# A change to a kernel

A Trainium2 kernel in raw Bass. Each change is traced through the code before it is run; then its result is given, and at the end why.

## The inputs

From the reference program:

~~~python
kernel_name = 'mk_xattn_seq_d4_seqx_r8_cc8a64'
~~~

The reference program's inputs, by name, type and shape:

~~~text
x: float32 [2, 512, 128]
ctx_1024: float32 [2, 77, 128]
L0_xattn_ln1_g: float32 [128]
L0_xattn_ln1_b: float32 [128]
L0_xattn_ln2_g: float32 [128]
L0_xattn_ln2_b: float32 [128]
L0_xattn_ln3_g: float32 [128]
L0_xattn_ln3_b: float32 [128]
L0_xattn_a1_wq: float32 [128, 128]
L0_xattn_a1_wk: float32 [128, 128]
L0_xattn_a1_wv: float32 [128, 128]
L0_xattn_a1_wo: float32 [128, 128]
L0_xattn_a1_bo: float32 [128]
L0_xattn_a2_wq: float32 [128, 128]
L0_xattn_a2_wk: float32 [128, 128]
L0_xattn_a2_wv: float32 [128, 128]
L0_xattn_a2_wo: float32 [128, 128]
L0_xattn_a2_bo: float32 [128]
L0_xattn_ff_w1: float32 [128, 1024]
L0_xattn_ff_b1: float32 [1024]
L0_xattn_ff_w2: float32 [512, 128]
L0_xattn_ff_b2: float32 [128]
L0_xattn_d_q1: float32 [1]
L0_xattn_d_k1: float32 [1]
L0_xattn_d_v1: float32 [1]
L0_xattn_d_w1: float32 [1]
L0_xattn_d_q2: float32 [1]
L0_xattn_d_k2: float32 [1]
L0_xattn_d_v2: float32 [1]
L0_xattn_d_w2: float32 [1]
L1_xattn_Wq: float32 [128, 128]
L1_xattn_bq: float32 [128]
L1_xattn_Wk: float32 [128, 128]
L1_xattn_bk: float32 [128]
L1_xattn_Wv: float32 [128, 128]
L1_xattn_bv: float32 [128]
L1_xattn_Wo: float32 [128, 128]
L1_xattn_ln_gamma: float32 [128]
L1_xattn_ln_beta: float32 [128]
L2_xattn_sa_wq: float32 [128, 128]
L2_xattn_sa_wk: float32 [128, 128]
L2_xattn_sa_wv: float32 [128, 128]
L2_xattn_sa_wo: float32 [128, 128]
L2_xattn_ca_wq: float32 [128, 128]
L2_xattn_ca_wk: float32 [128, 128]
L2_xattn_ca_wv: float32 [128, 128]
L2_xattn_ca_wo: float32 [128, 128]
L2_xattn_ff_w1: float32 [512, 128]
L2_xattn_ff_b1: float32 [512]
L2_xattn_ff_w2: float32 [128, 512]
L2_xattn_ff_b2: float32 [128]
L2_xattn_ln1_g: float32 [128]
L2_xattn_ln1_b: float32 [128]
L2_xattn_ln2_g: float32 [128]
L2_xattn_ln2_b: float32 [128]
L2_xattn_ln3_g: float32 [128]
L2_xattn_ln3_b: float32 [128]
L3_xattn_Wq: float32 [128, 128]
L3_xattn_bq: float32 [128]
L3_xattn_Wk: float32 [128, 128]
L3_xattn_bk: float32 [128]
L3_xattn_Wv: float32 [128, 128]
L3_xattn_bv: float32 [128]
L3_xattn_gamma: float32 [128]
L3_xattn_beta: float32 [128]
~~~

## The kernel

This version passes the check below. Parts that the changes do not touch are left out, as marked.

~~~python
from contextlib import ExitStack
import concourse.bass as bass
from concourse import mybir
F32 = mybir.dt.float32
BF16 = mybir.dt.bfloat16
F16 = mybir.dt.float16
ALU = mybir.AluOpType
ACT = mybir.ActivationFunctionType
AX_X = mybir.AxisListType.X
P = 128
B = 2
SEQ = 512
CTX = 77
D = 128
QT = SEQ // P
NT = B * QT
H0, DH0 = 16, 8
FF0 = 512
FF2 = 512
PAD = 32
# ... lines 21 to 28 left out
COLS = ["L0_ln1_g", "L0_ln1_b", "L0_ln2_g", "L0_ln2_b", "L0_ln3_g", "L0_ln3_b",
        "L1_bq", "L1_bk", "L3_bq", "L3_bk"]
ROWS = ["L0_a1_bo", "L0_a2_bo", "L0_ff_b2", "L1_bv", "L1_ln_gamma", "L1_ln_beta",
        "L2_ln1_g", "L2_ln1_b", "L2_ln2_g", "L2_ln2_b", "L2_ln3_g", "L2_ln3_b", "L2_ff_b2",
        "L3_bv", "L3_gamma", "L3_beta"]
DELTAS = ["d_q1", "d_k1", "d_v1", "d_w1", "d_q2", "d_k2", "d_v2", "d_w2"]
class Signal:
    def __init__(self, sem, book, name):
        self.sem, self.book, self.name, self.count = sem, book, name, 0
    def tick(self, event, by=1):
        self.count += by
        self.book[(self.name, event)] = self.count
        return self.sem, by
    def at(self, event):
        return self.sem, self.book[self.name, event] if self.book.get("full") else 1
    def last(self):
        return self.sem, self.count
class Layer:
    def __init__(self, name, w, heads, self_attention, causal, scale, q_bias=None, k_bias=None, v_bias=None,
                 out=True):
        self.name, self.w, self.H, self.dh = name, w, heads, D // heads
        self.self_attention, self.causal, self.scale = self_attention, causal, scale
        self.q_bias, self.k_bias, self.v_bias, self.out = q_bias, k_bias, v_bias, out
        self.groups = heads // 4
        self.keys = SEQ if self_attention else CTX
        self.key_tiles = QT if self_attention else 1
        self.key_rows = min(self.keys, P)
        per = 2 if self_attention else 8
        self.units = [(t, list(range(h, h + per))) for h in range(0, heads, per) for t in range(QT)]
        self.tiles = [(g, k, j) for g in range(self.groups) for k in range(self.key_tiles) for j in range(4)]
A1 = Layer("a1", ("L0_a1_wq", "L0_a1_wk", "L0_a1_wv", "L0_a1_wo"), 16, True, False, 8 ** -0.5)
A2 = Layer("a2", ("L0_a2_wq", "L0_a2_wk", "L0_a2_wv", "L0_a2_wo"), 16, False, False, 8 ** -0.5)
# ... lines 61 to 66 left out
QUANT_LAYERS = [A1, A2]
DEBUG = False
def first_of(layers, L, b, steps):
    n = 0
    for M in layers:
        if M is L:
            return n + b * len(steps(M))
        n += B * len(steps(M))
# ... lines 75 to 79 left out
def weave(threads):
# ... lines 81 to 83 left out
    while live:
        i = min((t for t in live if t not in waiting), key=lambda t: (clock[t], t))
        step = next(threads[i], None)
        if step is None:
            live.discard(i)
        elif isinstance(step, tuple):
# ... lines 90 to 96 left out
            elif lock in holder:
# ... lines 98 to 102 left out
def build(nc, book, x, ctx_t, weights, ff1, ff2, ff2b, cols, bias_cols, rows, deltas, ident_c, selector_c,
          masks_c, head_mask_c, out):
    with ExitStack() as ctx:
# ... lines 106 to 109 left out
        def signal(name):
            return Signal(ctx.enter_context(nc.semaphore(name)), book, name)
        W = sb("W", [P, len(WEIGHTS), D])
        W1 = sb("W1", [P, 2 * FF0])
        W2 = sb("W2", [P, FF0 // P, D])
        W3 = sb("W3", [P, FF2])
        W4 = sb("W4", [P, FF2 // P, D])
        C = sb("C", [P, len(COLS)])
        BC = sb("BC", [P, 2 * FF0 // P + FF2 // P])
        R_ = sb("Rrows", [P, len(ROWS), D])
        DL = sb("DL", [P, len(DELTAS)])
        IDF = sb("IDF", [P, P])
        IDB = sb("IDB", [P, P], BF16)
        IDH = sb("IDH", [P, P], F16)
# ... lines 124 to 126 left out
        QS_ = sb("QSc", [P, 2, 8])
        HALF = sb("HALF", [P, 8])
        X = sb("X", [P, NT, D])
        N = sb("N", [P, NT, D])
        HT = sb("HT", [P, B, SEQ])
        CT = sb("CT", [P, B * CTX])
# ... lines 133 to 136 left out
        QI = sb("QI", [P, B, SEQ], BF16)
        KI = sb("KI", [P, B, SEQ], BF16)
        BIG = sb("BIG", [P, B, H0, SEQ], BF16)
        BIG2 = sb("BIG2", [P, B, H0, SEQ], BF16)
        KBD = BIG
        KBC = sb("KBC", [P, B, H0, CTX], BF16)
        VI = sb("VI", [P, B, QT, D], BF16)
        VC = sb("VC", [P, B, D], BF16)
        NR = 3
        MX = sb("MX", [P, NR, 8])
        NM0 = sb("NM0", [P, NR, 8])
        Z = sb("Z", [P, NR, 8])
        RZ = sb("RZ", [P, NR, 8])
        RW = sb("RW", [P, NR, 8])
        EB = sb("EB", [P, 8, SEQ])
        E = EB[:, 0:2 * NR, :].rearrange("p (r i) c -> p r i c", i=2)
        PQ = sb("PQ", [P, NR, 2, SEQ], F16)
        PT = sb("PT", [P, 2, 2 * SEQ], BF16)
        OT = sb("OT", [P, B, SEQ])
# ... lines 156 to 159 left out
        KS = BIG2
        QS = BIG
        V1 = sb("V1", [P, B, QT, H0, PAD])
# ... lines 163 to 165 left out
        MT = sb("MT", [P, B, SEQ], BF16)
        OP = sb("OP", [P, B, 4, SEQ])
        RD = sb("RD", [P, NT, H0])
        GE = EB[:, 6:8, :]
        AG = OP
        RB = [psum(f"RB{i}", [P, 2, SEQ]) for i in range(2)]
        TB = [psum(f"TB{i}", [P, SEQ]) for i in range(2)]
        PV = psum("PVb", [P, SEQ])
# ... lines 174 to 181 stand in the diff
        stored = signal("stored")
        rows_transposed = signal("rows_transposed")
        projected = signal("projected")
        scores_ready = signal("scores_ready")
        probs_transposed = signal("probs_transposed")
        values_summed = signal("values_summed")
        output_projected = signal("output_projected")
# ... lines 189 to 202 left out
        maxima_ready = signal("maxima_ready")
        reciprocal_ready = signal("reciprocal_ready")
        probs_taken = signal("probs_taken")
        attention_rows = signal("attention_rows")
        split_begun = signal("split_begun")
        parts_ready = signal("parts_ready")
        values_ready = signal("values_ready")
        row_maxima_ready = signal("row_maxima_ready")
        shift_parts_ready = signal("shift_parts_ready")
        hidden_taken = signal("hidden_taken")
# ... lines 213 to 225 stand in the diff
        padding_set = signal("padding_set")
        padding_zeroed = signal("padding_zeroed")
        def col(name):
            i = COLS.index(name)
            return C[:, i:i + 1]
        def row(name, tiles):
            i = ROWS.index(name)
            return R_[:, i:i + 1, :].to_broadcast([P, tiles, D])
        def weight(name):
            return W[:, WEIGHTS.index(name), :]
        def tiles_of(b):
# ... lines 237 to 242 stand in the diff
        def whole_thread(b, f):
            yield from f.start(b)
            yield from f.pre_norm("ln1", b)
            yield from f.quantised_attention(A1, 0, b)
            yield from f.output(A1, b, "L0_a1_bo")
            yield from f.pre_norm("ln2", b)
            yield from f.quantised_attention(A2, 1, b)
            yield from f.output(A2, b, "L0_a2_bo")
# ... lines 251 to 265 left out
            yield from f.output(CA, b, None)
            yield from f.post_norm(CA.name, b, "L2_ln2_g", "L2_ln2_b", "std")
            yield from f.mlp("ff2", b, False)
            yield from f.post_norm("ff2n", b, "L2_ln3_g", "L2_ln3_b", "std")
            yield from f.queries(L3, b, "ff2n")
            yield from f.float_attention(L3, b)
            yield from f.post_norm(L3.name, b, "L3_gamma", "L3_beta", 1e-6)
# ... lines 273 to 300 stand in the diff
                dram, dst = parts_dram[w, L.name, b], QS if w == "q" else KS
                n = SEQ if w == "q" else L.keys
                sp.wait_ge(*parts_ready.at((w, L.name, b)))
                sp.dma_start(dram[:, :, 0:n].rearrange("t p c -> p t c"), PARTS[:, i, :, 0:n]).then_inc(
                    *parts_in_dram[w, b].tick(L.name, 16))
                if w == "q" and L is L1:
                    sp.wait_ge(*stack_cleared.at(b))
                if w == "k" and L is L1:
                    sp.wait_ge(*constants_set.at("all"))
                sp.wait_ge(*parts_in_dram[w, b].at(L.name))
                for block_no, part in enumerate(Q_PARTS if w == "q" else K_PARTS):
                    src = dram[part, :, 0:n].rearrange("(h d) c -> d h c", d=L.dh)
                    sp.dma_start(dst[block_no * L.dh:(block_no + 1) * L.dh, b, 0:L.H, 0:n], src).then_inc(
# ... lines 314 to 330 left out
            def output(L, b, bias):
# ... lines 332 to 350 left out
            def float_attention(L, b):
# ... lines 352 to 361 left out
                for pair in range(QT // 2):
                    yield T_RETURN
            def post_norm(name, b, gamma, beta, kind):
                yield T_STATS
                yield T_ROOT
                if name == L3.name:
                    out_v = out.rearrange("(t p) d -> p t d", p=P)
                    nc.sync.wait_ge(*residual_ready.at((name, b)))
                    nc.sync.dma_start(out_v[:, tiles_of(b), :], X[:, tiles_of(b), :]).then_inc(
                        *stored.tick("all", 16))
                yield T_SCALE
        @block.sync
        def _(sp):
            weave([whole_thread(b, Sync) for b in range(B)])
            sp.wait_ge(*stored.at("all"))
        class Tensor:
            mb_read = None
            rb_read = [None, None]
            rb_turn = 0
            tb_read = [None, None]
# ... lines 382 to 389 stand in the diff
                    pe.wait_ge(*Tensor.mb_read)
                for t in range(QT):
                    last = pe.transpose(MB[:, t * P:(t + 1) * P], src[:, b * QT + t, :], IDF[:, :])
                last.then_inc(*rows_transposed.tick((name, b)))
                Tensor.mb_read = rows_taken.at((name, b))
            def pre_norm(name, b):
                yield T_STATS
# ... lines 397 to 401 left out
            def project(what, L, b, src, width, reader):
                pe = nc.tensor
                pe.wait_ge(*Tensor.mb_read)
                pe.matmul(MB[:, 0:width], weight(L.w["qk".index(what)]), src, start=True, stop=True).then_inc(
                    *projected.tick((what, L.name, b)))
                Tensor.mb_read = reader
            def project_values(L, b, reader):
                pe = nc.tensor
                pe.wait_ge(*Tensor.mb_read)
                if L.self_attention:
                    for t in range(QT):
                        last = pe.matmul(MB[:, t * P:(t + 1) * P], HT[:, b, t * P:(t + 1) * P], weight(L.w[2]),
                                         start=True, stop=True)
                else:
                    last = pe.matmul(MB[0:CTX, 0:D], CT[:, b * CTX:(b + 1) * CTX], weight(L.w[2]), start=True,
                                     stop=True)
                last.then_inc(*projected.tick(("v", L.name, b)))
# ... lines 419 to 426 stand in the diff
                Tensor.project("k", L, b, src, L.keys, quantised.at(("k", L.name, b)))
                yield T_PROJECT
                yield T_SPREAD
                Tensor.project("q", L, b, HT[:, b, :], SEQ, quantised.at(("q", L.name, b)))
                yield T_PROJECT
                Tensor.project_values(L, b, quantised.at(("v", L.name, b)))
                yield T_PROJECT
                yield TAKE, "passes"
                yield TAKE, "row passes"
                base, count = unit_base(L, b), len(L.units)
                pe.wait_ge(*keys_spread.at((L.name, b)))
                pe.wait_ge(*quantised.at(("v", L.name, b)))
                for u in range(count + 4):
# ... lines 440 to 456 stand in the diff
                        if Tensor.tb_read[g % 2]:
                            pe.wait_ge(*Tensor.tb_read[g % 2])
                        th = TB[g % 2][:, :].bitcast(F16)
                        width = P if L.self_attention else CTX
                        for i in range(2):
                            for j in range(4):
                                m = 4 * i + j
                                last = pe.transpose(th[0:L.key_rows, m * P:(m + 1) * P],
                                                    PQ[:, g % NR, i, j * width:(j + 1) * width], IDH[:, :])
                        last.then_inc(*probs_transposed.tick(g))
                        Tensor.tb_read[g % 2] = probs_taken.at(g)
                    if u >= 4:
                        g = base + u - 4
                        t, heads = L.units[u - 4]
# ... lines 471 to 474 left out
                        for m, h in enumerate(heads):
                            o = PV[:, t * P + h * DH0:t * P + (h + 1) * DH0]
                            if L.self_attention:
                                for j in range(QT):
                                    c = (QT * m + j) * P
                                    last = pe.matmul(o, ptv[:, c:c + P], VI[:, b, j, h * DH0:(h + 1) * DH0],
                                                     start=(j == 0), stop=(j == QT - 1))
                            else:
                                last = pe.matmul(o, ptv[0:CTX, m * P:(m + 1) * P],
                                                 VC[0:CTX, b, h * DH0:(h + 1) * DH0], start=True, stop=True)
# ... lines 485 to 489 left out
            def output(L, b, bias):
# ... lines 491 to 496 left out
                for t in range(QT):
# ... lines 498 to 502 left out
            def mlp(name, b, gated):
                pe = nc.tensor
                w1, w2 = (W1, W2) if gated else (W3, W4)
                if not gated:
                    pe.wait_ge(*residual_ready.at((CA.name, b)))
                    Tensor.transpose_rows("ff2_x", b, X)
                yield TAKE, "passes"
                pe.wait_ge(*rows_taken.at(("ln3" if gated else "ff2_x", b)))
                for c in range(4):
                    slot = c % 2
                    if Tensor.tb_read[slot]:
                        pe.wait_ge(*Tensor.tb_read[slot])
# ... lines 515 to 518 left out
                    pe.matmul(TB[slot][:, :], w1[:, c * P:(c + 1) * P], HT[:, b, :], start=True,
                              stop=True).then_inc(*hidden_ready.tick((name, b, c)))
                    Tensor.tb_read[slot] = hidden_taken.at((name, b, c))
# ... lines 522 to 525 left out
                for t in range(QT):
# ... lines 527 to 532 left out
            def keys_values(L, b):
                src = HT[:, b, :] if L.self_attention else CT[:, b * CTX:(b + 1) * CTX]
                Tensor.project("k", L, b, src, L.keys, split_begun.at(("k", L.name, b)))
# ... lines 536 to 538 left out
            def queries(L, b, source):
                nc.tensor.wait_ge(*residual_ready.at((source, b)))
                Tensor.transpose_rows(L.name + "_x", b, X)
# ... lines 542 to 548 left out
            def score_tile(L, b, n):
# ... lines 550 to 554 left out
                slot = gn % 2
                pe.wait_ge(*Tensor.tb_read[slot])
                o = TB[slot][0:kn, lo:SEQ]
                pe.matmul(o, KS[:, b, h, k * P:k * P + kn], QS[:, b, h, lo:SEQ], start=True, stop=False)
                last = pe.matmul(o, SEL[:, h, 0:kn], MT[:, b, lo:SEQ], start=False, stop=not L.causal)
                if L.causal:
                    last = pe.matmul(TB[slot][0:kn, lo:lo + P], IDB[:, 0:kn], MASK[:, 1, :], start=False, stop=True)
                last.then_inc(*shifted_scores_ready.tick(gn))
                Tensor.tb_read[slot] = tile_exp_ready.at(gn)
            def value_tile(L, b, n):
# ... lines 565 to 572 left out
                pe.matmul(PV[PAD * j:PAD * (j + 1), lo:SEQ], V1[:, b, k, 4 * g + j, :], EB[:, gn % 8, lo:SEQ],
                          start=(k == 0), stop=(k == L.key_tiles - 1), skip_group_check=True).then_inc(
                    *values_added.tick(gn))
            def float_attention(L, b):
# ... lines 577 to 580 left out
                for u, (t, heads) in enumerate(L.units):
                    slot = Tensor.rb_turn = 1 - Tensor.rb_turn
                    pe.wait_ge(*Tensor.rb_read[slot])
                    for m, h in enumerate(heads):
                        q = QS[:, b, h, t * P:(t + 1) * P]
                        if L.self_attention:
                            w = (t + 1) * P
                            pe.matmul(RB[slot][:, m, 0:w], q, KS[:, b, h, 0:w], start=True, stop=False)
                            last = pe.matmul(RB[slot][:, m, t * P:w], IDB[:, :], MASK[:, 0, :], start=False,
                                             stop=True)
                        else:
                            o = RB[slot][:, m // 4, (m % 4) * CTX:(m % 4 + 1) * CTX]
                            masked = L.causal and t == 0
                            last = pe.matmul(o, q, KS[:, b, h, 0:CTX], start=True, stop=not masked)
                            if masked:
                                last = pe.matmul(o, IDB[:, :], MASK[:, 0, 0:CTX], start=False, stop=True)
                    last.then_inc(*row_scores_ready.tick((L.name, b, u)))
                    Tensor.rb_read[slot] = row_maxima_ready.at((L.name, b, u))
# ... lines 599 to 604 left out
                for t in range(QT):
                    last = pe.transpose(mb[:, t * P:(t + 1) * P], SP[:, b * QT + t, :], IDB[:, :])
# ... lines 607 to 621 left out
                for pair in range(QT // 2):
                    slot = Tensor.rb_turn = 1 - Tensor.rb_turn
                    pe.wait_ge(*Tensor.rb_read[slot])
                    for i in range(2):
                        t = 2 * pair + i
                        for g in range(L.groups):
                            last = pe.transpose(RB[slot][:, i, g * P:(g + 1) * P], OP[:, b, g, t * P:(t + 1) * P],
                                                IDF[:, :])
                    last.then_inc(*rows_returned.tick((L.name, b, pair)))
                    Tensor.rb_read[slot] = attention_rows.at((L.name, b, pair))
# ... lines 632 to 635 left out
                yield T_SCALE
        @block.tensor
        def _(pe):
            weave([whole_thread(b, Tensor) for b in range(B)])
        class Vector:
            parts_left = {}
            rb_turn = 0
# ... lines 643 to 649 stand in the diff
                        dve.reciprocal(s[:, 0:4], d)
                        dve.tensor_tensor(s[:, 6:7], d[:, 2:3], d[:, 3:4], ALU.mult)
                        dve.tensor_tensor(s[:, 4:5], d[:, 0:1], d[:, 1:2], ALU.mult).then_inc(*dve_link.tick(0))
                        dve.wait_ge(*dve_link.last())
                        dve.tensor_scalar(s[:, 4:5], s[:, 4:5], A1.scale, None, ALU.mult).then_inc(*dve_link.tick(0))
# ... lines 655 to 663 stand in the diff
                    last = dve.bn_stats(ST[:, t, :], X[:, t, :])
                last.then_inc(*dve_link.tick(0))
                dve.wait_ge(*dve_link.last())
                for t in range(b * QT, (b + 1) * QT):
                    last = dve.bn_aggr(MV[:, t, :], ST[:, t, :])
                last.then_inc(*dve_link.tick(0))
                dve.wait_ge(*dve_link.last())
                ts = tiles_of(b)
                var = MV[:, ts, 1:2].rearrange("p t o -> p (t o)")
                if kind == "std":
                    dve.tensor_scalar(VE[:, ts], var, D / (D - 1.0), None, ALU.mult).then_inc(
                        *variance_ready.tick((name, b)))
                else:
                    dve.tensor_scalar(VE[:, ts], var, kind, None, ALU.add).then_inc(*variance_ready.tick((name, b)))
            def scale_rows(b):
                dve = nc.vector
                for t in range(b * QT, (b + 1) * QT):
                    last = dve.tensor_scalar(N[:, t, :], X[:, t, :], MV[:, t, 0:1], RS[:, t:t + 1], ALU.subtract,
# ... lines 682 to 687 stand in the diff
                nc.vector.wait_ge(*root_ready.at((name, b)))
                Vector.scale_rows(b).then_inc(*rows_normalised.tick((name, b)))
                yield T_SCALE
                yield T_TAKE
            def post_norm(name, b, gamma, beta, kind):
                dve, ts = nc.vector, tiles_of(b)
                if name == L3.name:
                    dve.tensor_tensor(X[:, ts, :], X[:, ts, :], N[:, ts, :], ALU.add).then_inc(*dve_link.tick(0))
# ... lines 696 to 707 left out
                dve.tensor_tensor(N[:, ts, :], N[:, ts, :], row(gamma, QT), ALU.mult).then_inc(*dve_link.tick(0))
                dve.wait_ge(*dve_link.last())
                dve.tensor_tensor(X[:, ts, :], N[:, ts, :], row(beta, QT), ALU.add).then_inc(
# ... lines 711 to 713 left out
            def quantise(dst, src, recip, event):
                dve = nc.vector
                dve.wait_ge(*projected.at(event))
                k, n = src.shape[0], src.shape[-1]
                dve.tensor_scalar(T1[0:k, 0:n], src, recip[0:k], MAGIC, ALU.mult, ALU.add).then_inc(*dve_link.tick(0))
                dve.wait_ge(*dve_link.last())
                dve.tensor_scalar(T2[0:k, 0:n], T1[0:k, 0:n], MAGIC - 128.0, MAGIC + 127.0, ALU.max,
                                  ALU.min).then_inc(*dve_link.tick(0))
                dve.wait_ge(*dve_link.last())
                dve.tensor_scalar(dst, T2[0:k, 0:n], MAGIC, None, ALU.subtract).then_inc(*quantised.tick(event))
# ... lines 724 to 730 stand in the diff
                for h in range(H0):
                    dst = KBD[:, b, h, :] if L.self_attention else KBC[:, b, h, :]
                    last = dve.tensor_scalar(dst, KI[:, b, 0:L.keys], HM[:, h:h + 1], None, ALU.mult)
                last.then_inc(*keys_spread.tick((L.name, b)))
                yield T_SPREAD
                Vector.quantise(QI[:, b, :], MB[:, :], s[:, 0:1], ("q", L.name, b))
                yield T_PROJECT
# ... lines 738 to 740 left out
                else:
                    Vector.quantise(VC[0:CTX, b, :], MB[0:CTX, 0:D], s[:, 2:3], ("v", L.name, b))
                yield T_PROJECT
                yield TAKE, "passes"
                yield TAKE, "row passes"
                base, count = unit_base(L, b), len(L.units)
                nh = len(L.units[0][1])
# ... lines 748 to 756 stand in the diff
                            ins = dve.tensor_reduce(MX[:, g % NR, 0:8].rearrange("p (i j) -> p i j", i=2),
                                                    RB[g % 2][:, :, 0:4 * CTX].rearrange("p i (j c) -> p i j c", j=4),
                                                    AX_X, ALU.max)
# ... lines 760 to 766 stand in the diff
                    if 3 <= u < count + 3:
                        g = base + u - 3
                        dve.wait_ge(*probs_transposed.at(g))
                        if g >= 2:
                            dve.wait_ge(*values_summed.at(g - 2))
                        kn = L.key_rows
                        dve.tensor_scalar(PT[0:kn, g % 2, :], TB[g % 2][0:kn, :].bitcast(F16), ROUND_HALF + 255.0,
                                          ROUND_HALF, ALU.min, ALU.subtract).then_inc(*probs_taken.tick(g))
                    yield T_QUANT_UNIT[L.name]
                dve.wait_ge(*values_summed.at(base + count - 1))
                dve.tensor_scalar(N[:, tiles_of(b), :], PV[:, :].rearrange("p (t d) -> p t d", t=QT), s[:, 6:7],
                                  None, ALU.mult).then_inc(*attention_rows.tick((L.name, b)))
                yield GIVE, "row passes"
                yield GIVE, "passes"
            def add(event, b, bias):
                dve, ts = nc.vector, tiles_of(b)
                mb = MB[:, :].rearrange("p (t d) -> p t d", t=QT)
                dve.tensor_tensor(X[:, ts, :], X[:, ts, :], mb, ALU.add).then_inc(*output_added.tick(event))
                dve.wait_ge(*output_added.last())
                if bias:
                    dve.tensor_tensor(X[:, ts, :], X[:, ts, :], row(bias, QT), ALU.add).then_inc(*dve_link.tick(0))
# ... lines 788 to 793 stand in the diff
            def mlp(name, b, gated):
                dve, ts = nc.vector, tiles_of(b)
                yield TAKE, "passes"
                for c in range(4):
                    dve.wait_ge(*hidden_ready.at((name, b, c)))
                    if gated:
                        dve.wait_ge(*gelu_ready.at((name, b, c)))
                        ins = dve.scalar_tensor_tensor(out=AG[:, b, c, :], in0=TB[c % 2][:, :], scalar=BC[:, c:c + 1],
                                                       in1=GE[:, c % 2, :], op0=ALU.add, op1=ALU.mult)
                    else:
                        o = 2 * FF0 // P + c
                        ins = dve.tensor_scalar(AG[:, b, c, :], TB[c % 2][:, :], BC[:, o:o + 1], 0.0, ALU.add,
                                                ALU.max)
                    ins.then_inc(*hidden_taken.tick((name, b, c)))
# ... lines 808 to 811 left out
                if gated:
                    dve.tensor_tensor(X[:, ts, :], X[:, ts, :], row("L0_ff_b2", QT), ALU.add).then_inc(
# ... lines 814 to 816 left out
            def split(L, w, b, bias):
# ... lines 818 to 823 left out
                dve.tensor_scalar(x32, MB[:, 0:n], bias if bias is not None else 0.0, None, ALU.add).then_inc(
# ... lines 825 to 836 left out
            def keys_values(L, b):
# ... lines 838 to 842 left out
                if L.self_attention:
                    ins = dve.tensor_copy(V1[:, b, :, :, 0:L.dh],
                                          MB[:, :].rearrange("p (t h d) -> p t h d", t=QT, h=L.H))
                else:
                    src = MB[0:CTX, 0:D].rearrange("p (h d) -> p h d", h=L.H)
                    dst = V1[0:CTX, b, 0, 0:L.H, 0:L.dh]
                    if L.v_bias:
                        bias = R_[0:CTX, ROWS.index(L.v_bias), :].rearrange("p (h d) -> p h d", h=L.H)
                        ins = dve.tensor_tensor(dst, src, bias, ALU.add)
                    else:
                        ins = dve.tensor_copy(dst, src)
                ins.then_inc(*values_ready.tick((L.name, b)))
# ... lines 855 to 862 left out
            def float_attention(L, b):
                dve, ts = nc.vector, tiles_of(b)
                yield TAKE, "row passes"
                for u, (t, heads) in enumerate(L.units):
                    dve.wait_ge(*row_scores_ready.at((L.name, b, u)))
                    nm = NM[:, b * QT + t, heads[0]:heads[-1] + 1]
                    slot = Vector.rb_turn = 1 - Vector.rb_turn
                    if L.self_attention:
                        ins = dve.tensor_reduce(nm, RB[slot][:, :, 0:(t + 1) * P], AX_X, ALU.max, negate=True)
                    else:
                        ins = dve.tensor_reduce(nm.rearrange("p (i j) -> p i j", i=2),
                                                RB[slot][:, :, 0:4 * CTX].rearrange("p i (j c) -> p i j c", j=4),
                                                AX_X, ALU.max, negate=True)
                    ins.then_inc(*row_maxima_ready.tick((L.name, b, u)))
# ... lines 877 to 894 left out
                for pair in range(QT // 2):
                    dve.wait_ge(*rows_returned.at((L.name, b, pair)))
                    slot = Vector.rb_turn = 1 - Vector.rb_turn
                    src = RB[slot][:, :, 0:L.H * PAD].rearrange("p i (h c) -> p i h c", c=PAD)
                    tp = slice(b * QT + 2 * pair, b * QT + 2 * pair + 2)
                    dve.reciprocal(RD[:, tp, 0:L.H].rearrange("p i (h o) -> p i h o", o=1),
                                   src[:, :, :, L.dh:L.dh + 1]).then_inc(*dve_link.tick(0))
                    dve.wait_ge(*dve_link.last())
                    for i in range(2):
                        t = b * QT + 2 * pair + i
                        ins = dve.tensor_tensor(N[:, t, :].rearrange("p (h d) -> p h d", h=L.H), src[:, i, :, 0:L.dh],
                                                RD[:, t, 0:L.H].rearrange("p (h o) -> p h o", o=1)
                                                .to_broadcast([P, L.H, L.dh]), ALU.mult)
                    ins.then_inc(*attention_rows.tick((L.name, b, pair)))
                    attention_rows.tick((L.name, b), 0)
                    yield T_RETURN
                dve.wait_ge(*attention_rows.last())
        @block.vector
# ... lines 913 to 922 stand in the diff
                if gain:
                    ins = act.activation(dst, MB[:, :], ACT.Identity, bias=col(offset), scale=col(gain))
                else:
                    ins = act.copy(dst, MB[:, :])
                ins.then_inc(*rows_taken.tick((name, b)))
            def pre_norm(name, b):
# ... lines 929 to 931 left out
                Scalar.take_rows(name, b, HT[:, b, :], "L0_" + name + "_g", "L0_" + name + "_b")
# ... lines 933 to 937 left out
            def quantised_attention(L, n, b):
                act = nc.scalar
                yield T_PROJECT
                yield T_SPREAD
                yield T_PROJECT
                yield T_PROJECT
                yield TAKE, "passes"
# ... lines 945 to 965 stand in the diff
            def output(L, b, bias):
                Scalar.take_rows(L.name + "_o", b, OT[:, b, :])
                yield T_TAKE
                yield T_ADD
            def mlp(name, b, gated):
                act = nc.scalar
                if not gated:
                    Scalar.take_rows("ff2_x", b, HT[:, b, :])
                yield TAKE, "passes"
                act.wait_ge(*loaded_rest.at("all"))
                for c in range(4):
                    if gated:
# ... lines 978 to 982 left out
                        o = FF0 // P + c
                        act.activation(GE[:, c % 2, :], PV[:, :], ACT.Gelu, bias=BC[:, o:o + 1]).then_inc(
# ... lines 985 to 991 left out
            def queries(L, b, source):
                Scalar.take_rows(L.name + "_x", b, HT[:, b, :])
                yield T_TAKE
                yield T_SPLIT
                if L.self_attention:
                    yield from Scalar.keys_values(L, b)
# ... lines 998 to 1003 left out
            def float_attention(L, b):
# ... lines 1005 to 1014 left out
                base = tile_base(L, b)
                if L is L1 and b == 0:
                    act.wait_ge(*probs_rounded.at(unit_base(A2, B - 1) + len(A2.units) - 1))
                    act.wait_ge(*hidden_taken.at(("ff0", B - 1, 3)))
                for n in range(len(L.tiles) + 4):
                    if n < len(L.tiles):
                        g, k, j = L.tiles[n]
                        gn = base + n
# ... lines 1023 to 1026 left out
                        act.activation(EB[0:kn, gn % 8, lo:SEQ], TB[gn % 2][0:kn, lo:SEQ], ACT.Exp,
                                       scale=L.scale).then_inc(*tile_exp_ready.tick(gn))
                    m = n - 4
                    if m >= 0 and (m + 1) % (4 * L.key_tiles) == 0:
                        Scalar.take_group(L, b, m // (4 * L.key_tiles))
                    yield T_TILE[L.name]
                yield GIVE, "passes"
                for pair in range(QT // 2):
                    yield T_RETURN
        @block.scalar
        def _(act):
            weave([whole_thread(b, Scalar) for b in range(B)])
        class Pool:
            def start(b):
                pool = nc.gpsimd
                if b == 0:
# ... lines 1043 to 1049 stand in the diff
                e = HALF[:, 0:QT] if power < 0 else HALF[:, QT:2 * QT]
                pool.tensor_tensor(RS[:, ts], VE[:, ts], e, ALU.pow).then_inc(*root_ready.tick((name, b)))
            def pre_norm(name, b):
# ... lines 1053 to 1060 stand in the diff
                    pool.wait_ge(*constants_set.last())
                yield T_ROOT
                yield T_SCALE
                yield T_TAKE
            def post_norm(name, b, gamma, beta, kind):
                yield T_STATS
                Pool.root(name, b, 0.5 if kind == "std" else -0.5)
                yield T_ROOT
                yield T_SCALE
            def quantised_attention(L, n, b):
                pool = nc.gpsimd
                yield T_PROJECT
                yield T_SPREAD
                yield T_PROJECT
                yield T_PROJECT
                yield TAKE, "passes"
                yield TAKE, "row passes"
                base, count = unit_base(L, b), len(L.units)
                nh = len(L.units[0][1])
# ... lines 1080 to 1092 stand in the diff
                        pool.wait_ge(*reciprocal_ready.at(g))
                        pool.tensor_scalar(RW[:, r, 0:nh], RZ[:, r, 0:nh], QS_[:, n, 3:4], 1.0, ALU.mult,
                                           ALU.mult).then_inc(*factor_ready.tick(g))
                        pool.wait_ge(*factor_ready.last())
                        if g >= NR:
                            pool.wait_ge(*probs_transposed.at(g - NR))
                        for i in range(nh):
                            bank, at = i // per_bank, (i % per_bank) * L.keys
                            ins = pool.tensor_scalar(PQ[:, r, bank, at:at + L.keys], E[:, r, bank, at:at + L.keys],
                                                     RW[:, r, i:i + 1], ROUND_HALF, ALU.mult, ALU.add)
                        ins.then_inc(*probs_rounded.tick(g))
                    yield T_QUANT_UNIT[L.name]
# ... lines 1105 to 1111 stand in the diff
                yield T_ADD
            def mlp(name, b, gated):
                yield TAKE, "passes"
                for c in range(4):
                    yield T_CHUNK
                yield GIVE, "passes"
                yield T_MLP_OUT
            def keys_values(L, b):
                pool = nc.gpsimd
                if L is not L1:
# ... lines 1122 to 1135 left out
            def float_attention(L, b):
# ... lines 1137 to 1146 left out
                for pair in range(QT // 2):
                    yield T_RETURN
        @block.gpsimd
        def _(pool):
            weave([whole_thread(b, Pool) for b in range(B)])
def kernel(**inputs):
# ... lines 1153 to 1162 left out
    ff1 = np.concatenate([arr("L0_xattn_ff_w1"), arr("L2_xattn_ff_w1").T], axis=1)
    ff2 = arr("L0_xattn_ff_w2").reshape(FF0 // P, P, D).transpose(1, 0, 2)
    ff2b = arr("L2_xattn_ff_w2").T.reshape(FF2 // P, P, D).transpose(1, 0, 2)
    cols = np.stack([named(n) for n in COLS], axis=1)
    bias_cols = np.concatenate([arr("L0_xattn_ff_b1").reshape(-1, P), arr("L2_xattn_ff_b1").reshape(-1, P)]).T
    rows = np.stack([named(n) for n in ROWS])[None]
    deltas = np.concatenate([arr("L0_xattn_" + n).reshape(-1) for n in DELTAS])[None]
# ... lines 1170 to 1176 left out
    given = {
        "x": arr("x").reshape(B * SEQ, D), "ctx_t": arr("ctx_1024").reshape(B * CTX, D).T, "weights": weights,
        "ff1": ff1, "ff2": ff2, "ff2b": ff2b, "cols": cols, "bias_cols": bias_cols, "rows": rows,
        "deltas": deltas, "ident_c": ident, "selector_c": selector, "masks_c": masks, "head_mask_c": head_mask,
# ... lines 1181 to 1183 left out
    for _ in range(2):
# ... lines 1185 to 1187 left out
        out = nc.dram_tensor("out", (B * SEQ, D), F32, kind="ExternalOutput").ap()
# ... lines 1189 to 1191 left out
    return got.results[0]["out"].reshape(B, SEQ, D)
~~~

## The check

Each version is built for the chip and then run in the instruction-level simulator with its race detector on. The run must end, and the outputs must be finite and agree with the reference within bounds. A version can fail by a data race, a semaphore race, a deadlock, NaN or inf, wrong values, a read of memory that it has not written, or a refusal by the build. The simulator fills memory that was never written with NaN and refuses most reads of bytes that still belong to an earlier tile. The race detector takes semaphore waits and drains, with what follows from them, as order. Queue order serves between TensorE's matmuls and transposes, except in the row-tile case below; on another engine it does not order a compute instruction's write after an earlier compute instruction's read, whatever the distance. It also counts as data races, when nothing orders them, two engines on one PSUM bank and 32-partition quadrant, reads included; two matmuls from different row tiles of one tiling mode into one bank and quadrant; and two Pool instructions in which different Q7 cores both read or both write the same 16 partitions, the cores being counted from each operand's start partition. A wait on an engine's compute instruction covers its earlier compute instructions. Most reads of SBUF or PSUM bytes last written under another tensor's name are refused, padding included.

## Change 1, to the kernel above

~~~diff
--- before.py
+++ after.py
@@ -174,8 +174,10 @@
         MB = psum("MBb", [P, SEQ])
         parts_dram = {(w, L.name, b): nc.dram_tensor(f"{w}_parts_{L.name}_{b}", [3, P, SEQ], BF16).ap()
                       for w in "qk" for L in FLOAT_LAYERS for b in range(B)}
-        loaded_x = signal("loaded_x")
+        loaded_x = [signal(f"loaded_x{b}") for b in range(B)]
+        loaded_small = signal("loaded_small")
         loaded_first = signal("loaded_first")
+        loaded_rows = signal("loaded_rows")
         loaded_rest = signal("loaded_rest")
         parts_in_dram = {(w, b): signal(f"{w}_parts_in_dram{b}") for w in "qk" for b in range(B)}
         stacked = {(w, b): signal(f"{w}_stacked{b}") for w in "qk" for b in range(B)}
@@ -213,13 +215,13 @@
         dve_link = signal("dve_link")
         rows_taken = signal("rows_taken")
         exp_ready = signal("exp_ready")
+        shift_ready = signal("shift_ready")
         gelu_ready = signal("gelu_ready")
         shift_taken = signal("shift_taken")
         tile_exp_ready = signal("tile_exp_ready")
         group_taken = signal("group_taken")
         constants_set = signal("constants_set")
         root_ready = signal("root_ready")
-        shift_ready = signal("shift_ready")
         factor_ready = signal("factor_ready")
         probs_rounded = signal("probs_rounded")
         stack_cleared = signal("stack_cleared")
@@ -237,6 +239,7 @@
             return slice(b * QT, (b + 1) * QT)
         T_STATS, T_ROOT, T_SCALE, T_TAKE, T_PROJECT, T_SPREAD, T_ADD = 2.0, 1.3, 1.0, 1.5, 2.5, 4.0, 2.5
         T_QUANT_UNIT = {A1.name: 1.8, A2.name: 3.3}
+        T_START = [0.1, 18.0]
         T_SPLIT, T_STACK, T_CHUNK, T_MLP_OUT, T_SHIFT, T_RETURN = 3.0, 7.0, 3.0, 4.0, 1.0, 1.2
         T_MAX_UNIT = {L1.name: 0.8, SA.name: 1.1, CA.name: 0.8, L3.name: 0.8}
         T_TILE = {L1.name: 0.6, SA.name: 0.45, CA.name: 0.6, L3.name: 0.6}
@@ -273,28 +276,28 @@
         block = ctx.enter_context(nc.Block())
         class Sync:
             def start(b):
+                def load(dst, src, sig):
+                    nc.sync.dma_start(dst, src).then_inc(*sig.tick("all", 16))
+                xv = x.rearrange("(t p) d -> p t d", p=P)
+                load(X[:, tiles_of(b), :], xv[:, tiles_of(b), :], loaded_x[b])
                 if b == 0:
-                    def load(dst, src, sig):
-                        nc.sync.dma_start(dst, src).then_inc(*sig.tick("all", 16))
-                    xv = x.rearrange("(t p) d -> p t d", p=P)
-                    load(X[:, 0:QT, :], xv[:, 0:QT, :], loaded_x)
-                    load(C[:, :], cols, loaded_x)
-                    load(IDF[:, :], ident_c, loaded_x)
-                    load(DL[:, :], deltas.partition_broadcast(P).rearrange("p a n -> p (a n)"), loaded_x)
-                    load(X[:, QT:, :], xv[:, QT:, :], loaded_x)
+                    load(IDF[:, :], ident_c, loaded_small)
+                    load(C[:, :], cols, loaded_small)
+                    load(DL[:, :], deltas.partition_broadcast(P).rearrange("p a n -> p (a n)"), loaded_small)
                     load(W[:, 0:4, :], weights[:, 0:4, :], loaded_first)
                     load(HM[:, :], head_mask_c, loaded_first)
-                    load(CT[:, :], ctx_t, loaded_first)
-                    load(R_[:, :, :], rows.partition_broadcast(P).rearrange("p a n d -> p (a n) d"), loaded_first)
+                else:
+                    load(R_[:, :, :], rows.partition_broadcast(P).rearrange("p a n d -> p (a n) d"), loaded_rows)
+                    load(CT[:, :], ctx_t, loaded_rest)
                     load(W[:, 4:, :], weights[:, 4:, :], loaded_rest)
                     load(W1[:, :], ff1[:, 0:2 * FF0], loaded_rest)
-                    load(W3[:, :], ff1[:, 2 * FF0:], loaded_rest)
                     load(W2[:, :, :], ff2, loaded_rest)
-                    load(W4[:, :, :], ff2b, loaded_rest)
                     load(BC[:, :], bias_cols, loaded_rest)
                     load(SEL[:, :, :], selector_c, loaded_rest)
+                    load(W3[:, :], ff1[:, 2 * FF0:], loaded_rest)
+                    load(W4[:, :, :], ff2b, loaded_rest)
                     load(MASK[:, :, :], masks_c, loaded_rest)
-                yield 0.1
+                yield T_START[b]
             def stack(L, w, b):
                 sp = nc.sync
                 i = "qk".index(w)
@@ -382,8 +385,8 @@
             pv_read = None
             def start(b):
                 if b == 0:
-                    nc.tensor.wait_ge(*loaded_x.at("all"))
-                yield 0.1
+                    nc.tensor.wait_ge(*loaded_small.at("all"))
+                yield T_START[b]
             def transpose_rows(name, b, src):
                 pe = nc.tensor
                 if Tensor.mb_read:
@@ -419,8 +422,9 @@
                 Tensor.mb_read = reader
             def quantised_attention(L, n, b):
                 pe = nc.tensor
-                pe.wait_ge(*loaded_first.at("all"))
-                if L is A2:
+                if L is A1:
+                    pe.wait_ge(*loaded_first.at("all"))
+                else:
                     pe.wait_ge(*loaded_rest.at("all"))
                 pe.wait_ge(*rows_taken.at(("ln1" if L is A1 else "ln2", b)))
                 src = HT[:, b, :] if L.self_attention else CT[:, b * CTX:(b + 1) * CTX]
@@ -440,17 +444,19 @@
                     if u < count:
                         t, heads = L.units[u]
                         slot = (base + u) % 2
-                        if Tensor.rb_read[slot]:
-                            pe.wait_ge(*Tensor.rb_read[slot])
                         q = QI[:, b, t * P:(t + 1) * P]
                         for i in range(2):
+                            if u >= 2:
+                                pe.wait_ge(*exp_ready.at((base + u - 2, i)))
+                            elif Tensor.rb_read[slot]:
+                                pe.wait_ge(*Tensor.rb_read[slot])
                             if L.self_attention:
-                                last = pe.matmul(RB[slot][:, i, :], q, KBD[:, b, heads[i], :], start=True, stop=True)
+                                ins = pe.matmul(RB[slot][:, i, :], q, KBD[:, b, heads[i], :], start=True, stop=True)
                             else:
-                                last = pe.matmul(RB[slot][:, i, 0:4 * CTX], q,
-                                                 KBC[:, b, heads[4 * i]:heads[4 * i] + 4, :], start=True, stop=True)
-                        last.then_inc(*scores_ready.tick(base + u))
-                        Tensor.rb_read[slot] = exp_ready.at(base + u)
+                                ins = pe.matmul(RB[slot][:, i, 0:4 * CTX], q,
+                                                KBC[:, b, heads[4 * i]:heads[4 * i] + 4, :], start=True, stop=True)
+                            ins.then_inc(*scores_ready.tick((base + u, i)))
+                        Tensor.rb_read[slot] = exp_ready.at((base + u, 1))
                     if 3 <= u < count + 3:
                         g = base + u - 3
                         pe.wait_ge(*probs_rounded.at(g))
@@ -643,7 +649,7 @@
             def start(b):
                 dve = nc.vector
                 if b == 0:
-                    dve.wait_ge(*loaded_x.at("all"))
+                    dve.wait_ge(*loaded_small.at("all"))
                     for n in range(2):
                         d = DL[:, 4 * n:4 * n + 4]
                         s = QS_[:, n, :]
@@ -655,9 +661,7 @@
                         dve.wait_ge(*dve_link.last())
                         dve.tensor_scalar(s[:, 5:6], s[:, 4:5], -1.0, None, ALU.mult).then_inc(
                             *scalars_ready.tick(n))
-                    dve.tensor_copy(IDB[:, :], IDF[:, :])
-                    dve.tensor_copy(IDH[:, :], IDF[:, :])
-                yield 0.1
+                yield T_START[b]
             def statistics(name, b, kind):
                 dve = nc.vector
                 for t in range(b * QT, (b + 1) * QT):
@@ -682,6 +686,8 @@
                                              ALU.mult)
                 return last
             def pre_norm(name, b):
+                if name == "ln1":
+                    nc.vector.wait_ge(*loaded_x[b].at("all"))
                 Vector.statistics(name, b, 1e-5)
                 yield T_STATS
                 yield T_ROOT
@@ -724,7 +730,10 @@
                 dve.wait_ge(*quantised.last())
             def quantised_attention(L, n, b):
                 dve = nc.vector
-                dve.wait_ge(*loaded_first.at("all"))
+                if L is A1 and b == 0:
+                    dve.tensor_copy(IDB[:, :], IDF[:, :])
+                    dve.tensor_copy(IDH[:, :], IDF[:, :])
+                    dve.wait_ge(*loaded_first.at("all"))
                 s = QS_[:, n, :]
                 Vector.quantise(KI[:, b, 0:L.keys], MB[:, 0:L.keys], s[:, 1:2], ("k", L.name, b))
                 yield T_PROJECT
@@ -748,9 +757,9 @@
                 for u in range(count + 4):
                     if u < count:
                         g = base + u
-                        dve.wait_ge(*scores_ready.at(g))
                         if g >= NR:
                             dve.wait_ge(*shift_ready.at(g - NR))
+                        dve.wait_ge(*scores_ready.at((g, 1)))
                         if L.self_attention:
                             ins = dve.tensor_reduce(MX[:, g % NR, 0:2], RB[g % 2][:, :, :], AX_X, ALU.max)
                         else:
@@ -760,7 +769,7 @@
                         ins.then_inc(*maxima_ready.tick(g))
                     if 1 <= u <= count:
                         g = base + u - 1
-                        dve.wait_ge(*exp_ready.at(g))
+                        dve.wait_ge(*exp_ready.at((g, 1)))
                         if g >= NR:
                             dve.wait_ge(*factor_ready.at(g - NR))
                         dve.reciprocal(RZ[:, g % NR, 0:nh], Z[:, g % NR, 0:nh]).then_inc(*reciprocal_ready.tick(g))
@@ -788,6 +797,8 @@
                     dve.wait_ge(*dve_link.last())
             def output(L, b, bias):
                 yield T_TAKE
+                if L is A1 and b == 0:
+                    nc.vector.wait_ge(*loaded_rows.at("all"))
                 nc.vector.wait_ge(*output_projected.at((L.name, b)))
                 Vector.add((L.name, b), b, bias)
                 yield T_ADD
@@ -913,10 +924,11 @@
         def _(dve):
             weave([whole_thread(b, Vector) for b in range(B)])
         class Scalar:
+            scale = {}
             def start(b):
                 if b == 0:
-                    nc.scalar.wait_ge(*loaded_x.at("all"))
-                yield 0.1
+                    nc.scalar.wait_ge(*loaded_small.at("all"))
+                yield T_START[b]
             def take_rows(name, b, dst, gain=None, offset=None):
                 act = nc.scalar
                 act.wait_ge(*rows_transposed.at((name, b)))
@@ -945,21 +957,28 @@
                 yield TAKE, "row passes"
                 base, count = unit_base(L, b), len(L.units)
                 per_bank = len(L.units[0][1]) // 2
-                act.wait_ge(*scalars_ready.at(n))
+                if b == 0:
+                    act.wait_ge(*scalars_ready.at(n))
+                    Scalar.scale[n] = act.alloc_register(f"scale{n}")
+                    act.reg_load(Scalar.scale[n], QS_[0:1, n, 4:5].bitcast(mybir.dt.int32))
                 for u in range(count + 4):
                     if u < count:
                         g = base + u
                         r = g % NR
-                        act.wait_ge(*shift_ready.at(g))
+                        act.wait_ge(*maxima_ready.at(g))
+                        act.activation(NM0[:, r, 0:2 * per_bank], MX[:, r, 0:2 * per_bank], ACT.Copy,
+                                       scale=QS_[:, n, 5:6]).then_inc(*shift_ready.tick(g))
+                        act.wait_ge(*shift_ready.last())
                         if g >= NR:
                             act.wait_ge(*probs_rounded.at(g - NR))
                             act.wait_ge(*reciprocal_ready.at(g - NR))
                         for i in range(2 * per_bank):
                             bank, at = i // per_bank, (i % per_bank) * L.keys
                             ins = act.activation(E[:, r, bank, at:at + L.keys], RB[g % 2][:, bank, at:at + L.keys],
-                                                 ACT.Exp, bias=NM0[:, r, i:i + 1], scale=QS_[:, n, 4:5],
+                                                 ACT.Exp, bias=NM0[:, r, i:i + 1], scale=Scalar.scale[n],
                                                  accum_out=Z[:, r, i:i + 1])
-                        ins.then_inc(*exp_ready.tick(g))
+                            if i % per_bank == per_bank - 1:
+                                ins.then_inc(*exp_ready.tick((g, bank)))
                     yield T_QUANT_UNIT[L.name]
                 yield GIVE, "row passes"
                 yield GIVE, "passes"
@@ -1043,7 +1062,7 @@
                     pool.memset(HALF[:, 0:QT], -0.5)
                     pool.memset(HALF[:, QT:2 * QT], 0.5).then_inc(*constants_set.tick("powers"))
                     pool.wait_ge(*constants_set.last())
-                yield 0.1
+                yield T_START[b]
             def root(name, b, power):
                 pool, ts = nc.gpsimd, tiles_of(b)
                 pool.wait_ge(*variance_ready.at((name, b)))
@@ -1053,8 +1072,7 @@
                 pool = nc.gpsimd
                 yield T_STATS
                 Pool.root(name, b, -0.5)
-                if name == "ln1" and b == 1:
-                    pool.memset(EB[:, :, :], 0.0)
+                if name == "ln1" and b == 0:
                     pool.memset(SP[:, :, :], 0.0)
                     pool.memset(V1[:, :, :, :, :], 0.0)
                     pool.memset(BIG2[:, :, :, :].bitcast(F32), 0.0).then_inc(*constants_set.tick("all"))
@@ -1080,13 +1098,6 @@
                 per_bank = nh // 2
                 pool.wait_ge(*scalars_ready.at(n))
                 for u in range(count + 4):
-                    if u < count:
-                        g = base + u
-                        pool.wait_ge(*maxima_ready.at(g))
-                        if g >= NR:
-                            pool.wait_ge(*exp_ready.at(g - NR))
-                        pool.tensor_scalar(NM0[:, g % NR, 0:nh], MX[:, g % NR, 0:nh], QS_[:, n, 5:6], 1.0, ALU.mult,
-                                           ALU.mult).then_inc(*shift_ready.tick(g))
                     if 1 <= u <= count:
                         g = base + u - 1
                         r = g % NR
@@ -1105,7 +1116,7 @@
                 yield GIVE, "row passes"
                 yield GIVE, "passes"
                 if L is A1:
-                    pool.wait_ge(*scores_ready.at(base + count - 1))
+                    pool.wait_ge(*scores_ready.at((base + count - 1, 1)))
                     pool.memset(BIG[:, b, :, :].bitcast(F32), 0.0).then_inc(*stack_cleared.tick(b))
             def output(L, b, bias):
                 yield T_TAKE
~~~

### Trace

1. Hunks in order.
   - Signals: `loaded_x` becomes a list per batch. `loaded_small` and `loaded_rows` are new, and `shift_ready` moves in the list. `T_START = [0.1, 18.0]` is yielded by all five `start` bodies.
   - Sync: each thread loads its X half. IDF, C and DL go on `loaded_small`; R_ goes on `loaded_rows`; CT moves to `loaded_rest`.
   - Tensor: `loaded_small` wait; A1 waits `loaded_first`, A2 waits `loaded_rest`. Scores tick and are guarded per RB bank.
   - Vector: `loaded_x[b]` wait in ln1, IDB/IDH copies moved, `loaded_first` waited once, keys `(g, 1)`, `loaded_rows` wait in the A1 output of b=0.
   - Scalar: shift NM0 made by ScalarE, scale from a register, `exp_ready` ticks per bank.
   - Pool: memsets move to b=0, the EB memset goes, the NM0 block goes, and the `scores_ready` key changes.

2. Loads. `loaded_x[b]` counts to 16, `loaded_small` to 48 (IDF, C, DL), `loaded_rows` to 16. Every wait uses `at("all")`, which is the last booked count, so no partial sum can satisfy it. The Trainium skill's DMA page warns that an intermediate count says nothing about which bytes have landed; only full totals are waited on here.

3. Who reads X first? `Vector.statistics`, after `nc.vector.wait_ge(*loaded_x[b].at("all"))` for its own b. `scale_rows` is on the same queue, later. PE transposes X only after `residual_ready`. C is read by ScalarE in `take_rows` and IDF by PE in `transpose_rows`; both engines waited for `loaded_small` in the b=0 start. With both clocks at 0 the key `(clock[t], t)` puts b=0 first, so b=1 inherits that wait.

4. R_: `row(...)` readers are on VectorE. The first is `Vector.add` in A1's output for b=0, just behind the new wait. Could b=1 reach a row earlier? Its A1 pass needs the "passes" lock, held by b=0 from about 17.4 until 36 units of 1.8 later, and its own pass then takes as long. The b=0 output is issued well before.

5. CT: PE reads it in A2's projection, behind `else: pe.wait_ge(*loaded_rest.at("all"))`. L1 follows A2 in each thread. HM is read on VectorE; b=0 waits `loaded_first` at about clock 6, while b=1 starts at 18. W[0:4] is waited by PE in both A1 threads.

6. IDB and IDH copies carry no increment. PE uses IDH first at u=3, after `keys_spread`, which VectorE ticks later than the copies; a wait covers earlier compute instructions of that engine. IDB is used in the float layers, later still.

7. Pool memsets at b=0: `constants_set` goes 1 for "powers" and 2 for "all", so the count still rises in order. SP, V1 and BIG2 are cleared before any float layer, and for BIG2 consumers wait at "all". Clearing earlier overlaps only A1, which uses BIG, not BIG2.

8. EB memset removed: does anyone read unwritten EB? `value_tile` reads `EB[:, gn % 8, lo:SEQ]` over 128 partitions, though a cross layer's exp writes 77. EB slots 0 to 5 are E with r=0..2 and i=0..1; A1 writes each bank with `at = 0` and width 512 on all partitions for g=0,1,2. Slots 6 and 7 are GE, written in full by the gated gelu for c=0 and c=1. L1's first pass comes after `probs_rounded` of A2's last unit and `hidden_taken` of ("ff0", 1, 3). Everything is under the name EB, finite, and meets the V1 rows that were cleared. PE's wait on `tile_exp_ready` covers those earlier ScalarE writes. So the memset fed nothing.

9. Per-bank scores. RB[slot] is [P, 2, 512] fp32, one 2 KiB bank per i. At u=0 and u=1 PE waits `rb_read[slot]`. At u=2, bank 0 waits exp (base, 0) and bank 1 waits exp (base, 1). For A1 per_bank is 1, so ticks come at i=0 and 1; for A2 per_bank is 4, so at i=3 and 7, each after the last read of its bank. PE may then write bank 0 while ScalarE reads bank 1: different banks, no collision under the PSUM page. VectorE's maximum for that slot preceded exp through `maxima_ready`, and the next one waits scores (g, 1), which covers (g, 0). Last trip of A1, u=31: exp (base+29, i), ticked. The float layer that follows finds `rb_read` at (.., 1).

10. NM0 on ScalarE: does Copy at g overwrite NM0[r] while exp g-3 still reads it as bias? Queue order does not settle that. Copy waits `maxima_ready.at(g)`; that follows scores (g, 1), which for u>=2 follow exp (g-2, 1), a later ScalarE instruction than exp g-3. For u=0 and 1 of a later pass, VectorE has already waited exp of every earlier unit for its reciprocals, so the maximum again follows it. At g=3, u=3: exp (1, 1) covers exp 0. The hazard is ordered. The read-after-write is closed by `act.wait_ge(*shift_ready.last())`.

11. MX: VectorE rewrites slot r after `shift_ready.at(g - NR)`, which is now ScalarE's Copy, the only other reader. E and Z at g wait `probs_rounded` and `reciprocal_ready` of g-3. RW on Pool: `reciprocal_ready.at(g)` follows exp g, which waited `probs_rounded.at(g - NR)`. The removed Pool wait on exp g-3 guarded only NM0, and that write went with it. Pool's E reads follow `reciprocal_ready.at(g)`, hence exp (g, 1).

12. Cycle check at a middle trip, u=10: PE scores 10 need exp 8; maximum 10 needs shift 7; Copy and exp 10 need maximum 10 and probs 7; reciprocal 9 needs exp 9; Pool 9 needs transpose 6, which PE issued at u=9; PE transpose 7 needs probs 7. Every dependency points to the same or an earlier trip, with no loop. All engines yield the same T_START, so the weave stays the same on all.

13. Scale register. `scalars_ready.at(n)` follows `s[:, 5:6]` on VectorE and, before that, `s[:, 4:5]`, so `reg_load` sees a written value. DL is broadcast over partitions, so partition 0's bits hold for all. b=1 reuses the register after b=0, for n=0 and n=1 alike. The ScalarE page allows scale as an immediate or a pointer; whether the builder takes a register of fp32 bits as that immediate the Trainium skill does not say. This is the open risk, and its failure would be a refusal. Copy with a [P, 1] fp32 scale and zero bias is an SBUF to SBUF activation of an ordinary form.

14. Stale keys: the printed users of `exp_ready` and `scores_ready` all carry pairs, including Pool's `(base + count - 1, 1)`. Some lines are left out, and nothing printed uses an old key.

15. Weighing: no race, cycle or unwritten read is found. The riskiest new access is ScalarE's NM0 write against its own earlier bias reads, closed by `dve.wait_ge(*scores_ready.at((g, 1)))` with PE's exp wait behind it. The residual doubt is the register scale. The forecast is a pass.

Verdict before the run: it passes the check (chance of passing: 76 in 100).

### Result

The version passed the check.

## Why change 1 passed

A near version failed with a data race:

~~~text
RaceCondition: Single-core race (core 0)
WRITE(EB) without proper synchronization with prior op WRITE(EB) which is Pool instruction #9, but this WRITE is only synchronized with Pool instructions through #8.
Prior Instruction I-7962 :  PL Memset out=[dt.float32@EB_set:[[4096, 128], [1, 4096]]] mode=Const constant=0 
Current Instruction I-6540 : ACT Activation wait:S[shift_ready]>=1 out=[dt.float32@EB_set:[[4096, 128], [1, 512]], dt.float32@Z_set:[[24, 128], [1, 1]]] in=[dt.float32@RB0_set:[[1024, 128], [1, 512]], dt.float32@NM0_set:[[24, 128], [1, 1]], R[Activation_scale0], 0] func=ActivationFunctionType.Exp  update:S[exp_ready]++1
~~~

From that version to this one:

~~~diff
--- before.py
+++ after.py
@@ -1074,5 +1074,4 @@
                 Pool.root(name, b, -0.5)
                 if name == "ln1" and b == 0:
-                    pool.memset(EB[:, :, :], 0.0)
                     pool.memset(SP[:, :, :], 0.0)
                     pool.memset(V1[:, :, :, :, :], 0.0)
~~~

The easiest place to break was EB. E is `EB[:, 0:2 * NR, :]`, so the first exp of A1 writes the bytes that Pool's memset used to clear. In the passing kernel before the change that memset also stood. It was protected because Pool computed NM0 later on its own queue and ScalarE did `act.wait_ge(*shift_ready.at(g))`; a wait on an engine's compute instruction covers its earlier compute instructions, so the memset came first.

The change gives NM0 to ScalarE, so `shift_ready` now orders ScalarE only behind itself. In the near version `pool.memset(EB[:, :, :], 0.0)` still stood, in b=0's ln1. The message names I-7962 (Pool memset) and I-6540 (exp with `wait:S[shift_ready]>=1`), covered only through Pool instruction #8, likely the ln1 root; the memset is #9. The only differing line is that memset.

Deleting it removes the unordered writer, and no read needs it: A1's exps fill EB slots 0 to 5 on all partitions, and the gated GELU fills 6 and 7 before L1's first tile. The rule comes from the check's statement about waits and from the message.

The trace in hindsight. The forecast was right. Step 8 decided it on the reader's side: the memset supplied no bytes that anyone needed. Step 11 looked at the removed Pool block only for the wait it contained. It did not note that the block's `shift_ready` increment had also ordered ScalarE behind Pool's EB memset, so the reason for the deletion was missed. Step 7's "consumers wait at "all"" is shown for BIG2; the order of SP and V1 rests partly on left-out lines. The near message shows `R[Activation_scale0]` as the activation's scale, and the pass shows that the builder and checker accept it, which settles step 13's doubt for this check, not for a chip.

To carry over. When work that signals a semaphore moves from one engine to another, list the earlier writes on the old engine that its waiters relied on, such as one-time memsets, and check that each is still ordered or gone and that no reader needs its bytes.
